# A change to a kernel

A Trainium2 kernel in Tile. Each change is traced through the code before it is run; then its result is given, and at the end why.

## The inputs

From the reference program:

~~~python
kernel_name = 'mk_recurrent_d1_jaxref_r2_0768df'
_drawn_inputs = setup_inputs
def setup_inputs(seed: int=0):
    np.random.seed(seed)
    _w = jnp.asarray
    def _L0_attn_setup():
        import jax, jax.numpy as jnp
        import numpy as np
        B, T, D, R = (8, 1024, 1024, 4)
        key = jax.random.key(seed)
        ks = jax.random.split(key, 9)
        u = jax.random.normal(ks[0], (B, T, D), dtype=jnp.float32)
        a = 3.0 + 0.2 * jax.random.uniform(ks[1], (D,), dtype=jnp.float32)
        b = 0.02 * jax.random.normal(ks[2], (D,), dtype=jnp.float32)
        c = 0.02 * jax.random.normal(ks[3], (D,), dtype=jnp.float32)
        d = 0.02 * jax.random.normal(ks[4], (D,), dtype=jnp.float32)
        gate_w = jax.random.normal(ks[5], (D, D), dtype=jnp.float32) / np.float32(np.sqrt(D))
        gate_b = jnp.zeros((D,), dtype=jnp.float32)
        d_lr_u = 0.02 * jax.random.normal(ks[6], (D, R), dtype=jnp.float32)
        d_lr_v = 0.02 * jax.random.normal(ks[7], (R, D), dtype=jnp.float32)
        return {'u': u, 'a': a, 'b': b, 'c': c, 'd': d, 'gate_w': gate_w, 'gate_b': gate_b, 'd_lr_u': d_lr_u, 'd_lr_v': d_lr_v}
    _L0_attn_in = _L0_attn_setup()
    def _L0_ffn_setup():
        import jax, jax.numpy as jnp
        import numpy as np
        TOP_K = 2
        key = jax.random.key(seed)
        ks = jax.random.split(key, 5)
        B, S, D, INTER, E = (4, 1024, 1024, 1024, 8)
        x = jax.random.normal(ks[0], (B, S, D), dtype=jnp.float32)
        w1 = jax.random.normal(ks[1], (INTER, D), dtype=jnp.float32) * (1.0 / np.sqrt(D))
        w3 = jax.random.normal(ks[2], (INTER, INTER), dtype=jnp.float32) * (1.0 / np.sqrt(INTER))
        w2 = jax.random.normal(ks[3], (D, INTER), dtype=jnp.float32) * (1.0 / np.sqrt(INTER))
        wr = jax.random.normal(ks[4], (E, D), dtype=jnp.float32) * (1.0 / np.sqrt(D))
        return {'x': x, 'w1': w1, 'w3': w3, 'w2': w2, 'wr': wr}
    _L0_ffn_in = _L0_ffn_setup()
    _d = {'L0_attn_u': _L0_attn_in['u'], 'L0_attn_a': _L0_attn_in['a'], 'L0_attn_b': _L0_attn_in['b'], 'L0_attn_c': _L0_attn_in['c'], 'L0_attn_d': _L0_attn_in['d'], 'L0_attn_gate_w': _L0_attn_in['gate_w'], 'L0_attn_gate_b': _L0_attn_in['gate_b'], 'L0_attn_d_lr_u': _L0_attn_in['d_lr_u'], 'L0_attn_d_lr_v': _L0_attn_in['d_lr_v'], 'L0_ffn_w1': _L0_ffn_in['w1'], 'L0_ffn_w3': _L0_ffn_in['w3'], 'L0_ffn_w2': _L0_ffn_in['w2'], 'L0_ffn_wr': _L0_ffn_in['wr']}
    _x0 = _d['L0_attn_u']
    _d['L0_attn_u'] = jax.random.normal(jax.random.fold_in(jax.random.key(seed), 1), (4, 1024, 1024), dtype=_x0.dtype)
    del _x0
    return _d
def setup_inputs(seed=0):
    import zlib
    import numpy as np
    out = dict(_drawn_inputs(seed))
    spreads = {'L0_attn_gate_b': (0.0, 0.8)}
    factors = {'L0_attn_a': 8.0,
     'L0_attn_b': 8.0,
     'L0_attn_c': 8.0,
     'L0_attn_gate_w': 4.385,
     'L0_attn_d_lr_u': 8.0,
     'L0_attn_d_lr_v': 8.0,
     'L0_ffn_w1': 7.842,
     'L0_ffn_w3': 2.955,
     'L0_ffn_wr': 8.0}
    for name, (base, spread) in spreads.items():
        noise = np.random.default_rng([zlib.crc32(name.encode()), seed]).standard_normal(out[name].shape)
        drawn = base * np.exp(spread * noise) if base else spread * noise
        out[name] = jnp.asarray(drawn.astype(out[name].dtype))
    for name, factor in factors.items():
        out[name] = (out[name] * factor).astype(out[name].dtype)
    return out
~~~

## The kernel

This version passes the check below. Parts that the changes do not touch are left out, as marked.

~~~python
import heapq
from collections import deque
from contextlib import ExitStack
import concourse.bass as bass
import concourse.tile as tile
from concourse import mybir
from concourse.masks import make_identity
from concourse._compat import with_exitstack
F32 = mybir.dt.float32
I32 = mybir.dt.int32
U32 = mybir.dt.uint32
AF = mybir.ActivationFunctionType
ALU = mybir.AluOpType
AX = mybir.AxisListType
P = 128
Q = 256
SB = 4 * Q
@with_exitstack
def kernel_body(
    ctx: ExitStack,
    tc: tile.TileContext,
    x: bass.AP,
# ... lines 23 to 33 left out
):
    NTOK, D = x.shape
    KD = D // P
    CG = wr.shape[2]
    E = 8
    R = lr_u.shape[2]
    NS = NTOK // SB
    H = 512
    NT = SB // P
    EPS = 1e-5
    HB = ((0, 0), (0, 1), (1, 0), (1, 1))
    class Pinned:
        def __init__(self, engine):
            self.engine = engine
        def __getattr__(self, name):
            f = getattr(self.engine, name)
            def call(*args, **kwargs):
                r = f(*args, **kwargs)
                tc.keep_in_program_order(r)
                return r
            return call
    nc = tc.nc
    pe, dve, act, pool, sync = (
        Pinned(e) for e in (nc.tensor, nc.vector, nc.scalar, nc.gpsimd, nc.sync)
    )
    const = ctx.enter_context(tc.tile_pool(name="const", bufs=1))
    sp = ctx.enter_context(tc.tile_pool(name="sp", bufs=1))
    cp = ctx.enter_context(tc.tile_pool(name="cp", bufs=2))
    dramp = ctx.enter_context(tc.tile_pool(name="dramp", bufs=1, space=bass.MemoryType.DRAM))
    ps_x = ctx.enter_context(tc.tile_pool(name="ps_x", bufs=2, space=bass.MemoryType.PSUM))
    ps_z = ctx.enter_context(tc.tile_pool(name="ps_z", bufs=2, space=bass.MemoryType.PSUM))
    ps_y = ctx.enter_context(tc.tile_pool(name="ps_y", bufs=1, space=bass.MemoryType.PSUM))
    ps_sm = ctx.enter_context(tc.tile_pool(name="ps_sm", bufs=1, space=bass.MemoryType.PSUM))
    ps_acc = ctx.enter_context(tc.tile_pool(name="ps_acc", bufs=1, space=bass.MemoryType.PSUM))
    class Held:
        def __init__(self, home, uses):
            self.home, self.uses = home, uses
            self.tile = home.popleft()
        def __getitem__(self, key):
            return self.tile[key]
        def drop(self):
            assert self.uses > 0
            self.uses -= 1
            if self.uses == 0:
                self.home.append(self.tile)
    NB, NQ = 20, 18
    IDLE = 14
    blocks = deque(
        const.tile([P, 4, 2 * Q], F32, tag=f"b{i}", name=f"b{i}") for i in range(NB)
    )
    quarters = deque(
        const.tile([P, 2 * Q], F32, tag=f"q{i}", name=f"q{i}") for i in range(NQ)
    )
    def block(uses=1):
        return Held(blocks, uses)
    def quarter(uses=1):
        return Held(quarters, uses)
    ident = const.tile([P, P], F32, tag="ident", name="ident")
    make_identity(nc, ident)
    ones = const.tile([P, P], F32, tag="ones", name="ones")
    pool.memset(ones, 1.0)
    eps = const.tile([P, 1], F32, tag="eps", name="eps")
    pool.memset(eps, EPS)
    x_first = block()
    for n in range(2):
# ... lines 99 to 102 left out
    root = const.tile([P, 1], F32, tag="root", name="root")
    act.activation(root, eps, AF.Sqrt)
    sel = const.tile([P, CG], F32, tag="sel", name="sel")
    nc.gpsimd.memset(sel, 0.0)
    ids_i = const.tile([P, E], I32, tag="ids_i", name="ids_i")
    nc.gpsimd.iota(ids_i, pattern=[[1, E]], base=0, channel_multiplier=0)
    ids = const.tile([P, E], F32, tag="ids", name="ids")
    dve.tensor_reduce(
        sel[:, 0:E], ident.rearrange("p (g e) -> p e g", e=CG)[:, 0:E, :], AX.X, ALU.add
    )
    dve.tensor_copy(ids, ids_i)
    wr_sb = const.tile([P, KD, CG], F32, tag="wr", name="wr_sb")
    vec_sb = const.tile([P, 5, KD], F32, tag="vec", name="vec_sb")
    lru_sb = const.tile([P, KD, R], F32, tag="lru", name="lru_sb")
    lrv_sb = const.tile([P, KD, R], F32, tag="lrv", name="lrv_sb")
    usum = const.tile([P, KD, T // H], F32, tag="usum", name="usum")
    ug8 = const.tile([P, KD, E], F32, tag="ug8", name="ug8")
    y = const.tile([P, KD, CG], F32, tag="y", name="y")
    pool.memset(y, 0.0)
    acc = ps_acc.tile([P, H], F32, tag="acc", name="acc")
    todo = []
    seq = [0]
    def at(place, f, *args):
        seq[0] += 1
        heapq.heappush(todo, (place, seq[0], f, args))
    def run_todo(place):
        while todo and todo[0][0] <= place:
            p, _, f, args = heapq.heappop(todo)
            g = f(*args)
            if hasattr(g, "__next__"):
                resume(p, g)
    def resume(p, g):
        step = next(g, None)
        if step is not None:
            at(p + step, resume, p + step, g)
    order = {"u": (1, 2, 5, 6, 7, 4, 3), "m": (1, 5, 6, 2, 7, 4, 3)}
    line = []
    PLAIN_M = (2, 7)
    PLAIN_G = (1, 2)
    for i in order["u"]:
        line += [("u", 0, i, i == 1), ("g", 0, i, i in PLAIN_G)]
    line += [("m", 0, i, i in PLAIN_M) for i in order["m"]]
    for sb in range(1, NS):
        line += [("u", sb, i, False) for i in order["u"]]
        line += [("m", sb, i, False) for i in order["m"]]
    start = {}
    END = 0
    for kind, sb, i, plain in line:
        start[kind, sb, i] = END if kind != "g" else start["u", sb, i] + 3
        END += 8 if plain else 7
    xn = {}
    gates = {}
    def load_xn(sb, I, J, uses):
        t = block(uses)
        sync.dma_start(t.tile, xT[sb, I, J])
        xn[sb, I, J] = t
    def scales(o, v, sd, w):
        r0 = sp.tile([P, w], F32, tag=f"r{w}", name="r0")
        dve.reciprocal(r0, sd)
        e = sp.tile([P, w], F32, tag=f"e{w}", name="e")
        dve.scalar_tensor_tensor(e, r0, -0.5, r0, ALU.mult, ALU.mult)
        dve.tensor_mul(e, e, v)
        dve.scalar_tensor_tensor(o, e, 1.5, r0, ALU.add, ALU.mult)
    def part(t, a):
        return t[:, 2 * a : 2 * a + 2, :].rearrange("p b (k n) -> p (b k) n", n=Q)
    bc0 = {}
    def stats0(I, a, xb, lag):
        mv = sp.tile([P, 2, 2], F32, tag="mv", name=f"mv_{I}{a}")
        for tt in range(2):
            xt = xb[:, 2 * tt : 2 * tt + 2, :]
            bn = sp.tile([P, 2, nc.vector.BN_STATS_DIM], F32, tag=f"bn{tt}", name=f"bn_{I}{a}{tt}")
# ... lines 174 to 177 left out
        sd = sp.tile([P, 2], F32, tag="sd2", name=f"sd_{I}{a}")
        act.activation(sd, mv[:, :, 1], AF.Sqrt, bias=eps)
        dg = quarter()
        def diagonals(s, w):
            for tt in range(2):
                dve.tensor_scalar(
                    dg[:, (2 * s + tt) * P : (2 * s + tt + 1) * P],
                    ident,
                    w[:, tt : tt + 1],
                    None,
                    ALU.mult,
                )
        diagonals(0, mv[:, :, 0])
        v = sp.tile([P, 2], F32, tag="v2", name=f"v_{I}{a}")
        dve.tensor_scalar(v, mv[:, :, 1], EPS, None, ALU.add)
        rs = sp.tile([P, 2], F32, tag="rs", name=f"rs_{I}{a}")
        scales(rs, v, sd, 2)
        diagonals(1, rs)
        if (I, a) == (1, 1):
            bc = ps_sm.tile([P, 2, Q], F32, tag="sm", name="bc_11")
        elif (I, a) == (1, 0):
            bc = ps_y.tile([P, 2, Q], F32, tag="Y", name="bc_10")
        else:
            bc = acc.rearrange("p (s n) -> p s n", s=2)
        yield lag
        for s in range(2):
            pe.matmul(
                bc[:, s, :],
                ones,
                dg[:, s * Q : (s + 1) * Q],
                start=True,
                stop=True,
                skip_group_check=True,
            )
        dg.drop()
        bc0[I, a] = [bc[:, s, :] for s in range(2)]
    def norm0(I, a, J):
        p = part(xn[0, I, J], a)
        for s, op in ((0, ALU.subtract), (1, ALU.mult)):
            row = bc0[I, a][s].unsqueeze(1).to_broadcast([P, 4, Q])
            dve.tensor_tensor(p, p, row, op)
    def warm(n):
        for _ in range(n):
            pe.matmul(idle, ones, ident, start=True, stop=True, skip_group_check=True)
    def first_tokens():
        mv = sp.tile([P, 2, 2], F32, tag="mv", name="mv_00")
        bn = [
            sp.tile([P, 2, nc.vector.BN_STATS_DIM], F32, tag=f"bn{t}", name=f"bn_00{t}")
# ... lines 226 to 233 left out
        sd = sp.tile([P, 2], F32, tag="sd2", name="sd_00")
        act.activation(sd, mv[:, :, 1], AF.Sqrt, bias=eps)
        dg = quarter()
        rows = [
            ps_acc.tile([P, Q], F32, tag="rows", name="mean_00"),
            ps_sm.tile([P, Q], F32, tag="sm", name="scale_00"),
        ]
        bc0[0, 0] = rows
        def spread(s, w):
            d = dg[:, s * Q : (s + 1) * Q]
            for t in range(2):
                dve.tensor_scalar(
                    d[:, t * P : (t + 1) * P], ident, w[:, t : t + 1], None, ALU.mult
                )
            pe.matmul(rows[s], ones, d, start=True, stop=True, skip_group_check=True)
        spread(0, mv[:, :, 0])
        warm(2)
        v = sp.tile([P, 2], F32, tag="v2", name="v_00")
        dve.tensor_scalar(v, mv[:, :, 1], EPS, None, ALU.add)
        rs = sp.tile([P, 2], F32, tag="rs", name="rs_00")
        scales(rs, v, sd, 2)
# ... lines 255 to 258 left out
        def on(lo, hi, s, op):
            row = rows[s].unsqueeze(1).to_broadcast([P, hi - lo, Q])
            dve.tensor_tensor(p[:, lo:hi, :], p[:, lo:hi, :], row, op)
        on(0, 2, 0, ALU.subtract)
        on(0, 1, 1, ALU.mult)
        on(1, 2, 1, ALU.mult)
        on(2, 4, 0, ALU.subtract)
        on(2, 4, 1, ALU.mult)
    def stats(sb, bcs):
        sums = sp.tile([P, NT], F32, tag="sums", name=f"sums_{sb}")
        sq = sp.tile([P, NT], F32, tag="sq", name=f"sq_{sb}")
        st = sp.tile([P, 2, NT], F32, tag="st", name=f"st_{sb}")
# ... lines 271 to 280 left out
        v = sp.tile([P, NT], F32, tag="v8", name=f"v_{sb}")
        dve.tensor_scalar(v, sq, 1.0 / D, EPS, ALU.mult, ALU.add)
        sd = sp.tile([P, NT], F32, tag="sd8", name=f"sd_{sb}")
        act.activation(sd, v, AF.Sqrt)
        scales(st[:, 1, :], v, sd, NT)
        ts = ps_sm.tile([2 * NT, P], F32, tag="sm", name=f"ts_{sb}")
        yield 5
        pe.transpose(ts, st.rearrange("p s t -> p (s t)"), ident)
        stT = sp.tile([2 * NT, P], F32, tag="stT", name=f"stT_{sb}")
        yield 1
        dve.tensor_copy(stT, ts)
        flat = dramp.tile([2 * NT, P], F32, tag=f"flat_{sb}", name=f"flat_{sb}")
# ... lines 293 to 295 left out
    def squares(xb, t0, sums, sq, st):
# ... lines 297 to 301 left out
        dve.tensor_scalar(
            st[:, 0, t0 : t0 + 2], sums[:, t0 : t0 + 2], -1.0 / D, None, ALU.mult
        )
        yield 1
# ... lines 306 to 315 left out
    def norm(sb, bcs):
        flat = bcs[sb].rearrange("(o s i t) p -> o s i (t p)", o=1, s=2, i=4)
        held = {}
        def load(n):
            held[n] = quarter()
            sync.dma_start(
                held[n].tile.rearrange("p (s n) -> p s n", s=2),
                flat[:, :, n, :].to_broadcast([P, 2, Q]),
            )
        load(0)
        for I in range(2):
            for a in range(2):
# ... lines 328 to 331 left out
                bc = ps_acc.tile([P, 2, Q], F32, tag="rows", name=f"bc_{sb}{n}")
                act.copy(bc.rearrange("p s n -> p (s n)"), held[n].tile)
                held[n].drop()
                for J in range(2):
# ... lines 336 to 341 left out
    def route(sb):
        plT = ps_sm.tile([P, Q], F32, tag="sm", name=f"plT_{sb}")
# ... lines 344 to 356 left out
        lgT = sp.tile([P, Q], F32, tag="lgT", name=f"lgT_{sb}")
        dve.tensor_copy(lgT, plT)
        yield 2
        pl = ps_sm.tile([P, 2, P], F32, tag="sm", name=f"pl_{sb}")
# ... lines 361 to 364 left out
        lg = sp.tile([P, N8, E], F32, tag="lg", name=f"lg_{sb}")
# ... lines 366 to 370 left out
        mx = sp.tile([P, N8, 8], F32, tag="mx", name=f"mx_{sb}")
        ix = sp.tile([P, N8, 8], U32, tag="ix", name=f"ix_{sb}")
# ... lines 373 to 377 left out
        ixf = sp.tile([P, N8, 2], F32, tag="ixf", name=f"ixf_{sb}")
        dve.tensor_copy(ixf, ix[:, :, 0:2])
        df = sp.tile([P, N8], F32, tag="df", name=f"df_{sb}")
        dve.tensor_sub(df, mx[:, :, 0], mx[:, :, 1])
        yield 1
        g = sp.tile([P, 2, N8], F32, tag="g", name=f"g_{sb}")
        act.activation(g[:, 0, :], df, AF.Sigmoid)
        act.activation(g[:, 1, :], df, AF.Sigmoid, scale=-1.0)
        oh = sp.tile([P, 2, N8, E], F32, tag="oh", name=f"oh_{sb}")
        c = cp.tile([P, N8, CG], F32, tag="C", name=f"C_{sb}")
        pool.memset(c, 0.0)
        for j in range(2):
            dve.tensor_tensor(
# ... lines 391 to 407 left out
    T_OF = ((1, 0, None), (3, None, 0), (3, 1, None), (2, None, 1))
    T_AT = (1, 2, 4, 6)
    def load_w(name, KN, uses):
        t = block(uses)
        sync.dma_start(t.tile, weights[name][KN])
        return t
    def t_sum(o, t, s, j):
        p, q, e = T_OF[j]
        pool.tensor_tensor(o.tile, t[:, p], t[:, q] if q is not None else s[e].tile, ALU.subtract)
    def keep_quarter(name, i, j, o):
        d = dramp.tile([P, 2 * Q], F32, tag=f"{name}_{i}_{j}", name=f"{name}_{i}_{j}")
        sync.dma_start(d, o.tile)
        kept[name, i, j] = d
        o.drop()
    def keep_block(name, i, t):
        d = dramp.tile([P, 4, 2 * Q], F32, tag=f"{name}_T{i}", name=f"{name}_T{i}")
        sync.dma_start(d, t.tile)
        kept[name, i] = d
        t.drop()
    def fresh_sums(kind, i, t, keep):
        name = {"u": "w1", "g": "gw", "m": "w3"}[kind]
        s = []
        for j in range(4):
            o = quarter(1 + (j < 2) + keep)
            t_sum(o, t, s, j)
            s.append(o)
            if j in (1, 3):
                s[(j - 1) // 2 if j == 1 else 1].drop()
            op_ts[kind, 0, i, j] = o
            if keep:
                at(start[kind, 0, i] + 2 * T_AT[j], keep_quarter, name, i, j, o)
            if j < 3:
                yield (T_AT[j + 1] - T_AT[j]) * 2
        t.drop()
    def sub(eng, out, p, q, n=4, step=0.5):
        for h in range(0, 4, 4 // n):
            eng.tensor_tensor(
                out[:, h : h + 4 // n], p[:, h : h + 4 // n], q[:, h : h + 4 // n], ALU.subtract
            )
            yield step
    spare = [0]
    def spare_bank():
        spare[0] += 1
        return acc if spare[0] % 2 else ps_acc.tile([P, H], F32, tag="rows", name="spare")
    def with_bank(out, p, q, order=(0, 1, 2, 3), swap=False):
        def copy(j):
            ps = spare_bank()
            act.copy(ps, q[:, j])
            return ps
        ps = copy(order[0])
        yield 0.5
        for n, j in enumerate(order):
            ahead = copy(order[n + 1]) if n < 3 else None
            a, b = (ps, p[:, j]) if swap else (p[:, j], ps)
            dve.tensor_tensor(out[:, j], a, b, ALU.subtract)
            ps = ahead
            yield 0.5
    def late_sums(name, i):
        t = block()
        sync.dma_start(t.tile, weights[name][raw[i]] if i in raw else kept[name, i])
        yield 5
        s = []
        for j in range(4):
            o = quarter(1 + (j < 2))
            t_sum(o, t, s, j)
            s.append(o)
            if j in (1, 3):
                s[j // 2].drop()
            yield 2.5
            keep_quarter(name, i, j, o)
        t.drop()
    def load_kept(kind, sb, i):
        name = {"u": "w1", "m": "w3"}[kind]
        t = block()
        sync.dma_start(t.tile, weights[name][raw[i]] if i in raw else kept[name, i])
        op_t[kind, sb, i] = t
    def load_kept_sum(kind, sb, i, j):
        o = quarter()
        sync.dma_start(o.tile, kept[{"u": "w1", "m": "w3"}[kind], i, j])
        op_ts[kind, sb, i, j] = o
    def first_weights(kind, name, b1):
        keep = name == "w1"
        def S(i):
            return start[kind, 0, i]
        b = {1: b1}
        def load(key, KN, uses):
            b[key] = load_w(name, KN, uses)
        def one():
            op_t[kind, 0, 1] = b[1]
        def two():
            op_t[kind, 0, 2] = b[2]
        def five():
            yield from sub(pool, b[5], b[5], b[1])
            b[1].drop()
            op_t[kind, 0, 5] = b[5]
            if keep:
                keep_block(name, 5, b[5])
        def six():
            yield from with_bank(b[6], b[6], b[5])
            b[5].drop()
            op_t[kind, 0, 6] = b[6]
            if keep:
                keep_block(name, 6, b[6])
        def seven():
            yield from sub(pool, b[7], b[6], b[7])
            b[6].drop()
            op_t[kind, 0, 7] = b[7]
            if keep:
                keep_block(name, 7, b[7])
        def four():
            yield from with_bank(b[4], b[4], b[6])
            b[6].drop()
            op_t[kind, 0, 4] = b[4]
            if keep:
                keep_block(name, 4, b[4])
        def three():
            op_t[kind, 0, 3] = b[3]
        off = 0 if kind == "u" else 1
        one()
        at(-20 + off, lambda: load(2, (1, 0), 2))
        at(-19, two)
        at(-12 + off, lambda: load(5, (0, 1), 3 + keep))
        at(S(5) - 13, five)
        at(2 + off, lambda: load(6, (1, 1), 4 + keep))
        at(S(6) - 16, six)
        at(S(6) - 3 + off, lambda: load(7, (0, 0), 2 + keep))
        at(S(7) - 12, seven)
        at(S(6) + 8 + off, lambda: load(4, (1, 0), 2 + keep))
        at(S(4) - 14, four)
        at(S(3) - 14, lambda: load(3, (1, 1), 2))
        at(S(3) - 13, three)
        for i in order["u"][1:]:
            if kind == "g" and i in PLAIN_G:
                at(S(i) - 4, lambda i=i: op_t[kind, 0, i].drop())
                continue
            at(
                S(i) + 2 - (11 if i == 2 else 6),
                lambda i=i: fresh_sums(kind, i, op_t[kind, 0, i], keep),
            )
    def first_w3():
        def S(i):
            return start["m", 0, i]
        b = {}
        def load(key, KN, uses):
            b[key] = load_w("w3", KN, uses)
        def take(i, p=None, q=None):
            if p is not None:
                yield from sub(pool if i in (7, 4) else dve, b[i], b[p], b[q], 4, 1)
                (b[p] if i == q else b[q]).drop()
                keep_block("w3", i, b[i])
            op_t["m", 0, i] = b[i]
        for place, i, KN, uses in (
            (S(1) - 28, 1, (0, 0), 3),
            (S(1) - 27, 5, (0, 1), 4),
            (S(1) - 20, 6, (1, 1), 5),
            (S(2) - 14, 2, (1, 0), 2),
            (S(2) - 8, 7, (0, 0), 3),
            (S(7) - 10, 4, (1, 0), 3),
            (S(3) - 14, 3, (1, 1), 2),
        ):
            at(place, load, i, KN, uses)
        at(S(1) - 22, take, 1)
        at(S(1) - 18, take, 5, 5, 1)
        at(S(1) - 10, take, 6, 6, 5)
        at(S(2) - 8, take, 2)
        at(S(2) - 2, take, 7, 6, 7)
        at(S(7) - 3, take, 4, 4, 6)
        at(S(3) - 8, take, 3)
        for i in order["m"]:
            if i in PLAIN_M:
                at(S(i) - 4, lambda i=i: op_t["m", 0, i].drop())
                continue
            at(
                S(i) + 2 - {1: 16, 5: 12, 6: 10}.get(i, 6),
                lambda i=i: fresh_sums("m", i, op_t["m", 0, i], True),
            )
    S_OF = {
        1: (0, 0),
        2: (0, 1),
        4: (1, 1),
        5: "s1",
        6: "s2",
        3: "s4",
        7: "s3",
    }
    left = {}
    left_q = {}
    A_AT = (1, 2, 4, 5)
    def s_engine(kind, sb):
        return pool if kind == "u" and sb > 0 else dve
    def s1(kind, sb, n):
        eng = s_engine(kind, sb)
        a21, a22 = left[kind, sb, (1, 0)], left[kind, sb, (1, 1)]
        o = block(1 + n)
        for q in (3, 0, 1, 2):
            eng.tensor_tensor(o[:, q], a21[:, q], a22[:, q], ALU.add)
            if q == 0:
                yield 0.5
        a21.drop()
        a22.drop()
        left[kind, sb, "s1"] = o
    def s2(kind, sb, n):
        eng = s_engine(kind, sb)
        p, a11 = left[kind, sb, "s1"], left[kind, sb, (0, 0)]
        o = block(2 * n)
        for q in (2, 3, 0, 1):
            eng.tensor_tensor(o[:, q], p[:, q], a11[:, q], ALU.subtract)
            if q == 3:
                yield 0.5
        p.drop()
        a11.drop()
        left[kind, sb, "s2"] = o
    def s4(kind, sb, n):
        eng = s_engine(kind, sb)
        o, a12 = left[kind, sb, "s2"], left[kind, sb, (0, 1)]
        if (kind, sb) == ("u", 0):
            yield from with_bank(o, o, a12, (2, 3, 0, 1), True)
        else:
            for q in (2, 3, 0, 1):
                eng.tensor_tensor(o[:, q], a12[:, q], o[:, q], ALU.subtract)
                yield 0.5
        a12.drop()
        left[kind, sb, "s4"] = o
    def s3(kind, sb, n):
        eng = s_engine(kind, sb)
        a11, a21 = left[kind, sb, (0, 0)], left[kind, sb, (1, 0)]
        o = block(n)
        if (kind, sb) == ("u", 0):
            yield from with_bank(o, a11, a21, (2, 3, 0, 1))
        else:
            for q in (2, 3, 0, 1):
                eng.tensor_tensor(o[:, q], a11[:, q], a21[:, q], ALU.subtract)
                yield 0.5
        a11.drop()
        a21.drop()
        left[kind, sb, "s3"] = o
    def left_sums(kind, sb, i, n):
        a = left[kind, sb, S_OF[i]]
        s = []
        for j in range(4):
            o = quarter(n + (1, 1, 0, 0)[j])
            if j == 0:
                pool.tensor_tensor(o.tile, a[:, 2], a[:, 3], ALU.add)
            elif j == 1:
                pool.tensor_tensor(o.tile, s[0].tile, a[:, 0], ALU.subtract)
                s[0].drop()
            elif j == 2:
                pool.tensor_tensor(o.tile, a[:, 0], a[:, 2], ALU.subtract)
            else:
                pool.tensor_tensor(o.tile, a[:, 1], s[1].tile, ALU.subtract)
                s[1].drop()
            s.append(o)
            left_q[kind, sb, i, j] = o
            if j < 3:
                yield 2 * (A_AT[j + 1] - A_AT[j])
    def small(ps, A, B, start, stop, rows_first):
        for mt in range(2):
            for kt in range(2):
                w, m = (A, B) if rows_first else (B, A)
                pe.matmul(
                    ps[:, mt * Q : (mt + 1) * Q],
                    w[:, kt * Q + mt * P : kt * Q + (mt + 1) * P],
                    m[:, kt * Q : (kt + 1) * Q],
                    start=(start and mt == 0 and kt == 0),
                    stop=(stop and mt == 1 and kt == 1),
                    skip_group_check=True,
                )
    tiles = {}
    class Half:
        def __init__(self, kind, sb, i, plain):
            self.kind, self.sb, self.i, self.plain = kind, sb, i, plain
            self.tag = f"{kind}{sb}_{i}"
            self.rows_first = kind == "m"
        def begin(self):
            kind, sb, i = self.kind, self.sb, self.i
            src = kind if kind != "g" else "u"
            self.A = left[src, sb, S_OF[i]]
            self.src = src
            self.t = op_t[kind, sb, i]
            self.X = ps_x.tile([P, 2 * Q], F32, tag="X", name=f"X_{self.tag}")
            self.Z = ps_z.tile([P, 2 * Q], F32, tag="Z", name=f"Z_{self.tag}")
            self.prev, self.dst = targets(kind, sb, i)
        def first(self, q, ps):
            if self.prev is None:
                act.copy(self.dst[:, q], ps)
            else:
                dve.tensor_add(self.dst[:, q], ps, self.prev[:, q])
            if self.plain:
                self.whole(q)
        def more(self, q, ps):
            dve.tensor_add(self.dst[:, q], ps, self.dst[:, q])
            self.whole(q)
        def whole(self, q):
            whole(self.kind, self.sb, self.i, q)
        def step(self, n):
# ... lines 703 to 706 left out
            s = [left_q.get((self.src, self.sb, self.i, j)) for j in range(4)]
            def go(ps, a, b, start, stop):
                small(ps, a, b, start, stop, self.rows_first)
            if self.plain:
                q = ((0, 1, 2, 3) if self.i == 1 else (0, 3, 1, 2))[n // 2]
                ps = self.X if n // 2 % 2 == 0 else self.Z
                go(ps, A[:, q // 2 * 2 + n % 2], t[:, n % 2 * 2 + q % 2], n % 2 == 0, n % 2 == 1)
                if n % 2:
                    self.first(q, ps)
            elif n == 0:
                go(self.X, A[:, 0], t[:, 0], True, False)
                self.first(0, self.X)
            elif n == 1:
                go(self.Z, s[0].tile, ts[0].tile, True, False)
                self.first(3, self.Z)
                s[0].drop()
# ... lines 723 to 728 left out
            elif n == 3:
                Y = ps_y.tile([P, 2 * Q], F32, tag="Y", name=f"Y_{self.tag}")
                go(Y, A[:, 1], t[:, 2], True, True)
                self.more(0, Y)
            elif n == 4:
# ... lines 734 to 737 left out
            elif n == 5:
                go(self.Z, s[3].tile, t[:, 3], False, True)
                self.more(1, self.Z)
                s[3].drop()
            elif n == 6:
                go(self.X, A[:, 3], ts[3].tile, False, True)
                self.first(2, self.X)
                self.whole(2)
# ... lines 746 to 749 left out
    def targets(kind, sb, i):
        T = tiles
        k = (kind, sb)
        uses = {"u": {"c11": 3, "c12": 2, "c21": 2, "c22": 2}}.get(kind, {})
        def new(name):
            T[k + (name,)] = block(uses.get(name, 1))
            return T[k + (name,)]
        early2 = order["u" if kind == "g" else kind].index(2) < order[
            "u" if kind == "g" else kind
        ].index(6)
        if i == 1:
            return None, new("c21" if early2 else "c11")
        if i == 5:
            return None, new("c22")
        if i == 2:
            if early2:
                return T[k + ("c21",)], new("c11")
            return T[k + ("c11",)], T[k + ("c11",)]
        if i == 6:
            c12 = new("c12")
            if early2:
                return T[k + ("c21",)], T[k + ("c21",)]
            return T[k + ("c11",)], new("c21")
        if i == 3:
            return T[k + ("c12",)], T[k + ("c12",)]
        return T[k + ("c21",)], T[k + ("c21",)]
    def whole(kind, sb, i, q):
        k = (kind, sb)
# ... lines 778 to 797 left out
            act.activation(c[:, q], c[:, q], AF.Silu)
            if q == 2:
                h2[I, J] = c
                if sb < NS - 1 and (I, 1 - J) in h2:
                    at(here[0] + 6, scatter, sb, [(I, 0), (I, 1)])
                    if I == 0:
                        at(here[0] + 6, route, sb + 1)
        elif q == 2:
            at(here[0] + 1, gated, sb, I, J, c)
    h2 = {}
    def scatter(sb, blocks):
        for n in range(4):
            a, mt = n // 2, n % 2
            for I, J in blocks:
                g = 2 * J + n % 2
                pe.matmul(
                    acc[g * CG : (g + 1) * CG, :],
                    gates[sb][:, I * 4 + n, :],
                    h2[I, J][:, 2 * a : 2 * a + 2, mt * Q : (mt + 1) * Q],
                    start=(not scattered and n < 2),
                    stop=(sb == NS - 1 and (I, J) in ((1, 1), (1, 0)) and n >= 2),
                )
        for IJ in blocks:
            h2.pop(IJ).drop()
        scattered.append(blocks)
    scattered = []
    def gated(sb, I, J, c):
        xb = xn[sb, I, J]
        for b in range(2):
            for mt in range(2):
                m = J * 4 + b * 2 + mt
                def piece(t):
                    return t.tile.rearrange("p (a b) (m n) -> p a b m n", b=2, n=Q)[:, :, b, mt, :]
                ps = spare_bank().rearrange("p (a n) -> p a n", a=2)
                act.activation(ps, piece(c), AF.Sigmoid, bias=vec_sb[:, 4, m : m + 1])
                yield 2
                dve.scalar_tensor_tensor(
                    piece(c),
                    ps,
                    1.0,
                    piece(xb),
                    ALU.mult,
                    ALU.mult,
                    accum_out=usum[:, m, sb * 2 + I : sb * 2 + I + 1],
                )
                yield 0.5
        if sb == 0 and I == 0:
            yield 0.5
            act.copy(
                ug8[:, J * 4 : J * 4 + 4, :].rearrange("p (b m) e -> p b m e", b=2),
                c.tile.rearrange("p (a b) (m n) -> p a b m n", b=2, n=Q)[:, 0, :, :, 0:E],
            )
        xb.drop()
        c.drop()
    def recurrence():
        av, bv, cv, dv = (vec_sb[:, i, :] for i in range(4))
        um = const.tile([P, KD], F32, tag="um", name="um")
        dve.tensor_reduce(um, usum, AX.X, ALU.add)
        dve.tensor_scalar(um, um, 1.0 / T, None, ALU.mult)
        uv = const.tile([P, KD, R], F32, tag="uv", name="uv")
        dve.tensor_mul(uv, lru_sb, um.unsqueeze(2).to_broadcast([P, KD, R]))
        part_r = const.tile([P, R], F32, tag="part_r", name="part_r")
        dve.tensor_reduce(part_r, uv.rearrange("p k r -> p r k"), AX.X, ALU.add)
        yield 12
        pr = ps_sm.tile([P, R], F32, tag="sm", name="pr")
        pe.matmul(pr, ones, part_r, start=True, stop=True)
        yield 1.5
        rk = const.tile([P, R], F32, tag="rk", name="rk")
        dve.tensor_copy(rk, pr)
        yield 1
        dve.tensor_mul(uv, lrv_sb, rk.unsqueeze(1).to_broadcast([P, KD, R]))
        pd = const.tile([P, KD], F32, tag="pd", name="pd")
        dve.tensor_reduce(pd, uv, AX.X, ALU.add)
        deff = const.tile([P, KD], F32, tag="deff", name="deff")
        dve.scalar_tensor_tensor(deff, pd, 1.0 / max(1.0, float(R)), dv, ALU.mult, ALU.add)
        aa = const.tile([P, KD], F32, tag="aa", name="aa")
        act.activation(aa, av, AF.Tanh)
        yield 1
        first = const.tile([P, KD], F32, tag="first", name="first")
        dve.tensor_scalar(first, aa, 1e-6, None, ALU.max)
        dve.reciprocal(first, first)
        dve.tensor_mul(first, first, aa)
        def along(v):
            return v.unsqueeze(2).to_broadcast([P, KD, E])
        yield 1
        bu = const.tile([P, KD, E], F32, tag="bu", name="bu")
# ... lines 884 to 886 left out
        aab = const.tile([P, KD, E], F32, tag="aab", name="aab")
        dve.tensor_copy(aab, along(aa))
        s = const.tile([P, KD, E], F32, tag="s", name="s")
# ... lines 890 to 900 left out
    def load_x0(I, a, n=2):
        xb = block()
        row = I * H + a * 2 * P
        w = 2 * D // n
        for h in range(n):
            t, c = h * w // D, h * w % D
            sync.dma_start(
                xb.tile.rearrange("p h d -> p (h d)")[:, h * w : (h + 1) * w],
                x[row + t * P : row + (t + 1) * P, c : c + w],
            )
        x0[I, a] = xb
    def consts():
        sync.dma_start(wr_sb, wr)
        sync.dma_start(vec_sb, vecs)
        sync.dma_start(lru_sb, lr_u)
        sync.dma_start(lrv_sb, lr_v)
    def copy_rows(n):
        lo = max(n * 2 * P, E)
        sync.dma_start(out[lo : (n + 1) * 2 * P, :], x[lo : (n + 1) * 2 * P, :])
    USES = {(0, 0): 4, (0, 1): 3, (1, 0): 3, (1, 1): 3}
    G = {(0, 0): 2, (0, 1): 2, (1, 0): 1, (1, 1): 2}
    idle = ps_y.tile([P, P], F32, tag="Y", name="idle")
# ... lines 923 to 926 left out
    def first_half(name, b):
        sync.dma_start(first_b[name][:, b::2, :], weights[name][0, 0][:, b::2, :])
# ... lines 929 to 942 left out
    at(-15, load_xn, 0, 1, 1, USES[1, 1] + G[1, 1])
    at(-10, first_tokens)
    at(-8, lambda: stats0(0, 1, x0[0, 1], 12.4))
    at(4.6, lambda: stats0(1, 0, x0[1, 0], 4.800000000000001))
    at(4.5, norm0, 0, 1, 0)
    at(8, lambda: stats0(1, 1, x0[1, 1], 6))
    at(6, norm0, 0, 0, 1)
    at(9, norm0, 0, 1, 1)
    at(10, norm0, 1, 0, 0)
    at(12, norm0, 1, 0, 1)
    at(15, norm0, 1, 1, 0)
    at(18, norm0, 1, 1, 1)
    at(26, consts)
    for IJ in HB:
        at(0, lambda IJ=IJ: left.__setitem__(("u", 0, IJ), xn[(0,) + IJ]))
    halves = []
    for kind, sb, i, plain in line:
        h = Half(kind, sb, i, plain)
        halves.append(h)
        S = start[kind, sb, i]
        n = 2 if sb == 0 and kind == "u" and i not in PLAIN_G else 1
        if kind != "g" and not plain:
            at(S + 2 - 8, left_sums, kind, sb, i, n)
        if kind != "g" and sb > 0:
            at(S - 10, load_kept, kind, sb, i)
            for j in range(4):
                at(S + 2 * T_AT[j] - 9, load_kept_sum, kind, sb, i, j)
    for sb in range(NS):
        n = 2 if sb == 0 else 1
        U = {i: start["u", sb, i] for i in range(1, 8)}
        at(U[5] - (12 if sb > 1 else 7), s1, "u", sb, n)
        at(U[5] - (9 if sb > 1 else 6), s2, "u", sb, n)
        at(U[7] - 10, s3, "u", sb, n)
        at(U[3] - (16 if sb == 0 else 8.6), s4, "u", sb, n)
        if sb == 0:
            at(U[5] + 2, route, sb)
        M = {i: start["m", sb, i] for i in range(1, 8)}
        at(M[5] - 8, s1, "m", sb, 1)
        at(M[5] - 4, s2, "m", sb, 1)
        at(M[7] - 12, s3, "m", sb, 1)
        at(M[3] - 12, s4, "m", sb, 1)
        if sb > 0:
            for r in range(6 if sb < NS - 1 else 4):
                at(U[1] + 14 * r, copy_rows, 6 * (sb - 1) + r)
        if sb + 1 < NS:
            bcs = {}
            at(M[1] - (46 if sb == 0 else 40), stats, sb + 1, bcs)
            for k, (I, J) in enumerate(HB):
                at(M[1] + (12 if sb == 0 else 4) + 3 * k, load_xn, sb + 1, I, J, USES[I, J])
            at(M[1] + (20 if sb == 0 else 8), norm, sb + 1, bcs)
            for IJ in HB:
                at(
                    M[1] + 26,
                    lambda sb=sb, IJ=IJ: left.__setitem__(
                        ("u", sb + 1, IJ), xn[(sb + 1,) + IJ]
                    ),
                )
    at(start["m", NS - 1, 1] - 6, recurrence)
    first_w3()
    at(start["m", 0, 1] + 14, late_sums, "w1", 1)
    for n, i in enumerate(PLAIN_M):
        at(start["u", 1, 1] + 4 + 14 * n, late_sums, "w3", i)
    w2_sb = {}
    def load_w2(n, h):
        t = block()
        sync.dma_start(t.tile, w2[n, :, 4 * h : 4 * h + 4, :])
        w2_sb[n, h] = t
# ... lines 1010 to 1013 left out
    def rows():
        end = block()
        yR, xR = end[:, 0, 0:Q], end[:, 0, Q : 2 * Q]
        pool.memset(xR, 0.0)
        for w in range(4):
            sync.dma_start(xR[CG * w : CG * w + E, :], x[0:E, w * Q : (w + 1) * Q])
        yield 2
        ty = ps_sm.tile([P, 2, P], F32, tag="sm", name="ty")
        for j in range(2):
            for w in range(4):
                pe.matmul(
                    ty[CG * w : CG * (w + 1), j, :],
                    y[:, 2 * w + j, :],
                    ident,
                    start=True,
                    stop=True,
                    skip_group_check=True,
                )
        yield 1
        dve.tensor_copy(yR, ty.rearrange("e j p -> e (j p)"))
        accT = const.tile([P, KD, CG], F32, tag="accT", name="accT")
        pool.memset(accT, 0.0)
        fin.update(y=yR, x=xR, o=end[:, 1, 0:Q], accT=accT, half=end[:, 1, Q : Q + 4 * E])
        yield 20
        last = block()
        fin.update(accs=last[:, 0], accB=last[:, 1])
    def most():
        accs = fin["accs"]
        act.copy(accs[:, Q:H], acc[:, Q:H])
        dve.tensor_copy(accs[:, 0:Q], acc[:, 0:Q])
        yield 2
        tT = ps_sm.tile([P, 4, P], F32, tag="sm", name="tT")
# ... lines 1046 to 1052 left out
    def part_out(ks, start, stop):
        for k in ks:
            for w in range(4):
                pe.matmul(
                    fin["p"][w * CG : (w + 1) * CG, :],
                    fin["accT"][:, k, :],
                    w2_sb[w // 2, k // 4][:, k % 4, w % 2 * Q : (w % 2 + 1) * Q],
                    start=(start and k == ks[0]),
                    stop=(stop and k == ks[-1]),
                    skip_group_check=True,
                )
    def the_rest():
        accB = ps_acc.tile([P, H], F32, tag="rows", name="accB")
        accBs, accT, half = fin["accB"], fin["accT"], fin["half"]
        c = h2[0, 1]
        p = fin["p"] = ps_z.tile([P, Q], F32, tag="Z", name="pp")
        def last_block(b):
            for n in range(4):
                a, mt = n // 2, n % 2
                pe.matmul(
                    accB[n * CG : (n + 1) * CG, b * Q : (b + 1) * Q],
                    gates[NS - 1][:, n, :],
                    c[:, 2 * a + b, mt * Q : (mt + 1) * Q],
                    start=(b == 1),
                    stop=True,
                    skip_group_check=True,
                )
        last_block(1)
        dve.tensor_copy(accBs[:, Q:H], accB[:, Q:H])
        part_out(range(4), True, False)
        ta = ps_sm.tile([P, 4, E], F32, tag="sm", name="ta")
        for b in (1, 0):
# ... lines 1085 to 1087 left out
            for k in (2 * b, 2 * b + 1):
                pe.matmul(
                    ta[:, k, :],
                    accBs[:, k * P : (k + 1) * P],
                    sel[:, 0:E],
                    start=True,
                    stop=True,
                    skip_group_check=True,
                )
            if b == 1:
# ... lines 1098 to 1104 left out
        for w in range(4):
            (sync, act)[w % 2].dma_start(
                out[0:E, w * Q : (w + 1) * Q], o[CG * w : CG * w + E, :]
            )
    at(END - 24, rows)
    at(start["m", NS - 1, 7] + 15, scatter, NS - 1, [(0, 0), (1, 1)])
    at(END + 1.5, scatter, NS - 1, [(1, 0)])
    at(END + 1.6, most)
    at(END + 6, the_rest)
    steps = sorted(
        (start[kind, sb, i] + 2 * n, k, n)
        for k, (kind, sb, i, plain) in enumerate(line)
        for n in range(8 if plain else 7)
    )
# ... lines 1119 to 1137 left out
):
    import numpy as np
    import concourse.bacc as bacc
    from concourse.bass_utils import run_bass_kernel_spmd
    B, T, D = L0_attn_u.shape
    KD = D // P
    def contraction_first(w, cols):
        w = np.asarray(w)
        n = w.shape[0] // cols
        return np.ascontiguousarray(w.reshape(n, cols, w.shape[1] // P, P).transpose(0, 3, 2, 1))
    def blocks(w):
        w = np.asarray(w).reshape(2, 2, Q, 2, 2, 2, P)
        return np.ascontiguousarray(w.transpose(3, 0, 6, 4, 1, 5, 2)).reshape(2, 2, P, 4, 2 * Q)
    def token_blocks(x):
        x = np.asarray(x).reshape(-1, 2, 2, Q, 2, 2, 2, P)
        return np.ascontiguousarray(x.transpose(0, 1, 4, 7, 2, 5, 6, 3)).reshape(
            -1, 2, 2, P, 4, 2 * Q
        )
    vecs = [L0_attn_a, L0_attn_b, L0_attn_c, L0_attn_d, L0_attn_gate_b]
    R = L0_attn_d_lr_u.shape[1]
# ... lines 1158 to 1178 left out
    args = {
        n: nc.dram_tensor(f"in_{n}", a.shape, mybir.dt.from_np(a.dtype), kind="ExternalInput").ap()
        for n, a in arrays.items()
    }
    out = nc.dram_tensor("out", (B * T, D), F32, kind="ExternalOutput").ap()
    with tile.TileContext(nc) as tc:
        kernel_body(tc, **args, out=out, T=T)
    r = run_bass_kernel_spmd(nc, [{f"in_{n}": a for n, a in arrays.items()}], core_ids=[0])
    return r.results[0]["out"].reshape(B, T, D)
~~~

## The check

Each version is built for the chip and then run in the instruction-level simulator with its race detector on. The run must end, and the outputs must be finite and agree with the reference within bounds. A version can fail by a data race, a semaphore race, a deadlock, NaN or inf, wrong values, a read of memory that it has not written, or a refusal by the build. The simulator fills memory that was never written with NaN and refuses most reads of bytes that still belong to an earlier tile. Tile gives a tile its slot at its first write; tiles of one tag take their slots in the order in which the code first writes them, while other ready work may be reordered; a deadlock over slots is found when the kernel is built.

## Change 1, to the kernel above

~~~diff
--- before.py
+++ after.py
@@ -552,7 +552,10 @@
             b[key] = load_w("w3", KN, uses)
         def take(i, p=None, q=None):
             if p is not None:
-                yield from sub(pool if i in (7, 4) else dve, b[i], b[p], b[q], 4, 1)
+                if i in (7, 4):
+                    yield from sub(pool, b[i], b[p], b[q], 4, 1)
+                else:
+                    yield from with_bank(b[i], b[p], b[q])
                 (b[p] if i == q else b[q]).drop()
                 keep_block("w3", i, b[i])
             op_t["m", 0, i] = b[i]
@@ -568,7 +571,7 @@
             at(place, load, i, KN, uses)
         at(S(1) - 22, take, 1)
         at(S(1) - 18, take, 5, 5, 1)
-        at(S(1) - 10, take, 6, 6, 5)
+        at(S(1) - 8, take, 6, 6, 5)
         at(S(2) - 8, take, 2)
         at(S(2) - 2, take, 7, 6, 7)
         at(S(7) - 3, take, 4, 4, 6)
@@ -973,7 +976,7 @@
         at(U[5] - (12 if sb > 1 else 7), s1, "u", sb, n)
         at(U[5] - (9 if sb > 1 else 6), s2, "u", sb, n)
         at(U[7] - 10, s3, "u", sb, n)
-        at(U[3] - (16 if sb == 0 else 8.6), s4, "u", sb, n)
+        at(U[3] - (12 if sb == 0 else 8.6), s4, "u", sb, n)
         if sb == 0:
             at(U[5] + 2, route, sb)
         M = {i: start["m", sb, i] for i in range(1, 8)}
~~~

### Trace

1. The diff, in order.
 - Hunk 1: `take(5)` and `take(6)` of w3 leave the pure `dve` subtraction for `with_bank`. New accesses: ACT copies into `spare_bank()` (`acc`, or a new `ps_acc` tile of tag "rows", bufs=1) and DVE reads of them.
 - Hunk 2: `take(6)` moves from S(1)-10 to S(1)-8.
 - Hunk 3: the sb 0 `s4`, already a `with_bank` user, moves from U[3]-16 to U[3]-12.

2. Places. `line` for sb 0 gives 8 to u1, g1 and g2 and 7 to the other u and g entries. So u1=0, u2=16, u5=31, u6=45, u7=59, u4=73, u3=87 and m1=101; g starts 3 after its u. Hence `s4` moves from 71 to 75, `take(5)` is at 83, `take(6)` moves from 91 to 93.

3. Are results ready for their consumers? `s4` ends at 77.5, and `left_sums("u",0,3)` is at 87-6=81. `take(5)` ends at 85.5 against `fresh_sums` of m5 at 98. `take(6)` ends at 95.5 against 107. The in-place overwrite of "s2" falls after g6's last step at 48+12=60. These readers all follow.

4. Operands and counts: DVE gets one PSUM input and one SBUF input, and ACT writes fp32 to PSUM, so both are legal. The w3 drops in `take` are the same in number. Block counts close.

5. Can other holders of a spare bank overlap? `gated` takes a bank, writes a sigmoid, does `yield 2`, and only then reads it on DVE. It is queued by `at(here[0] + 1, gated, ...)` when q == 2 completes. Part of `whole` is left out; the target structure makes i=2, 7, 4, 3 the finishing products. With the step place as `here[0]`, g7's n=6 is at 62+12=74, so `gated` runs 75 to 85; g4's is at 88, so 89 to 99.

6. Earlier bank users: six for u at 29, six for g at 32, `gated` at 34 to 44, `s3` at 49, four for u at 59 and for g at 62. Each takes four banks, 24 calls in all among printed lines. The old `s4` at 71 ended at 73.5, ahead of the `gated` at 75. The old `take` used no bank. So the long `gated` holds had no competitor.

7. Trip by hand at 75. An odd call gives `acc`, an even one a new "rows" tile.
 - 75: `s4` call 25 writes `acc`. Its sequence number is from setup, so it goes first. Then `gated` call 26 writes "rows", to be read at 77.
 - 75.5: `s4` call 27 writes `acc` again before DVE reads call 25. The DVE read traced afterwards gets the second quarter's data: already a wrong value.
 - 76: `s4` call 28 asks for a new "rows" tile; DVE subtracts call 27.
 - 76.5: call 29 takes `acc`; DVE subtracts with call 28.
 - 77: `gated` reads call 26 on DVE.

8. Does the second "rows" tile get its slot? With bufs=1, ACT's copy 28 waits for release of tile 26, whose last reader is the DVE instruction of place 77. DVE is wrapped by `Pinned`, with `tc.keep_in_program_order(r)`, so that reader stays behind the subtraction of place 76.5, which needs copy 28. Copy 28 waits on the reader, the reader on the subtraction, the subtraction on copy 28. That is a cycle, and no other slot breaks it.

9. The same question for `take(5)` at 83. `gated` call 32 writes "rows" at 82.5 and reads at 84.5. `take` call 33 is `acc` at 83, call 34 is "rows" at 83.5, and its subtraction comes at 84, before 84.5. The same cycle arises again, independently of hunk 3.

10. `take(6)` at 93 beside `gated` from 89: `gated` call 41 holds `acc` from 94 to 96; `take` call 43 overwrites `acc` at 94.5. That alone gives wrong gates. Were an unseen caller to flip the parity, steps 7 and 9 would become overwrites of `acc`, and this one would become the "rows" cycle: tile 41 unread until 96, with a newer "rows" tile read at 95. A cycle remains with either parity.

11. Weighing: overwritten `acc` data would give wrong values, but only in a kernel that runs. The slot cycle is met while the kernel is built and holds on every schedule, because ACT and DVE orders are fixed. The forecast is a deadlock over the "rows" slot; the remaining doubt is the unprinted part of `whole`.

Verdict before the run: it deadlocks (chance of passing: 4 in 100).

### Result

The version deadlocked.

~~~text
DeadlockException: Deadlock detected!
Tile spare_1022 (needed by I-1023, InstTensorCopy from kernel.py::51) is waiting for a slot of tag 'rows' of pool 'ps_acc' (bufs=1); all of that tag's slots are held by spare_1012.
If the tiles on a line above must be live at the same time, raise bufs= for their tag or give some of them another tag.
  line 1187, in kernel: with tile.TileContext(nc) as tc:
~~~

## Trying a fix

Step 8 found it: `spare_1022` is the "rows" tile that copy I-1023 cannot open while `spare_1012` awaits `gated`'s later read. Step 10's `acc` overwrite is the same slip. A repair must separate the two holders: "rows" for `gated`, `acc` for `with_bank`, read before refilling.

~~~diff
--- before.py
+++ after.py
@@ -446,20 +446,16 @@
             )
             yield step
-    spare = [0]
     def spare_bank():
-        spare[0] += 1
-        return acc if spare[0] % 2 else ps_acc.tile([P, H], F32, tag="rows", name="spare")
+        return ps_acc.tile([P, H], F32, tag="rows", name="spare")
     def with_bank(out, p, q, order=(0, 1, 2, 3), swap=False):
         def copy(j):
-            ps = spare_bank()
-            act.copy(ps, q[:, j])
-            return ps
-        ps = copy(order[0])
+            act.copy(acc, q[:, j])
+        copy(order[0])
         yield 0.5
         for n, j in enumerate(order):
-            ahead = copy(order[n + 1]) if n < 3 else None
-            a, b = (ps, p[:, j]) if swap else (p[:, j], ps)
+            a, b = (acc, p[:, j]) if swap else (p[:, j], acc)
             dve.tensor_tensor(out[:, j], a, b, ALU.subtract)
-            ps = ahead
+            if n < 3:
+                copy(order[n + 1])
             yield 0.5
     def late_sums(name, i):
~~~

Each refill of either bank now comes after its last read in program order, so no wait points forward, even inside `gated`'s holds. All three hunks stay. The printed `with_bank` spans do not overlap one another, nor do the `gated` spans, and `scatter` reaches `acc` only after m1 begins. No PSUM is added. The remaining risk is an unprinted user of `acc` or `spare_bank`. Chance of passing: 86 in 100.

The patched version passed the check.

The run confirms that no "rows" cycle is left; the patch cures the fault for the check, and the patched version was not run on a chip. It gives up an overlap: `with_bank` no longer copies the next quarter into a second bank before the current subtraction, for its earlier users too. That `gated` spans stay apart rests on left-out lines of `whole`. The three hunks passed together, so none is proven alone. The "must" before the patch is too strong: places that keep each `with_bank` span outside the `gated` spans would also avoid the cycle.

## Why change 1 failed

The case turns on one rule: where two tiles share one slot, the last read of the older tile must not wait, directly or through the fixed order of an engine, for anything that needs the newer tile. It comes from bufs=1 for tag "rows" together with the order that `Pinned` fixes on DVE; `spare_bank()` alternated by count and asked nothing about readers. Before the change, timing protected these lines: `s4` ended at 73.5, and `take` used no bank.

On a chip. The build stops while the instructions are being ordered, so no program exists and nothing reaches a chip.

The trace in hindsight. Step 8 decided it, and its call numbers and places hold, as do those of step 9.

Steps 5 to 10 rest on left-out lines of `whole` for the places of `gated`. The failing result settles that a "rows" cycle exists, not which pair of places came first; the message names the tile that holds the slot, and that its reader is in `gated` follows from the trace. The overwrite of `acc` (steps 7 and 10) was never run by itself. The patched version lacks it among the printed users, because `with_bank` refills `acc` only after its subtraction is traced and `gated` no longer writes there. Step 4's "Block counts close" shows no count; the passing run, with the same block calls, bears it out.

To carry over. When a change moves a user of alternating scratch banks, or adds one, lay its places beside every other user's write-to-read interval. With one slot per tag and pinned engine order, a second tile whose reader comes before the first tile's reader on that engine closes a cycle.
